# A change to a kernel

A Trainium2 kernel in raw Bass. Each change is traced through the code before it is run; then its result is given, and at the end why.

## The inputs

From the reference program:

~~~python
kernel_name = 'mk_flamingo_gated_d1_seqx_r8_34ac9a'
~~~

The reference program's inputs, by name, type and shape:

~~~text
x: float32 [16, 128, 256]
ctx_2048: float32 [16, 128, 256]
g_xattn: float32 [1]
g_ffn: float32 [1]
L0_xattn_ssm_kernel: float32 [16, 256]
L0_xattn_D: float32 [16]
L0_ffn_w_norm: float32 [256]
L0_ffn_w_router: float32 [256, 32]
L0_ffn_w_gate: float32 [32, 256, 176]
L0_ffn_w_up: float32 [32, 256, 176]
L0_ffn_w_down: float32 [32, 176, 256]
L0_ffn_sw_gate: float32 [256, 704]
L0_ffn_sw_up: float32 [256, 704]
L0_ffn_sw_down: float32 [704, 256]
L0_ffn_w_shared_gate: float32 [256, 1]
~~~

## The kernel

This version passes the check below. Parts that the changes do not touch are left out, as marked.

~~~python
from contextlib import ExitStack
import concourse.bass as bass
from concourse import mybir
F32 = mybir.dt.float32
F32R = mybir.dt.float32r
BF16 = mybir.dt.bfloat16
U32 = mybir.dt.uint32
ALU = mybir.AluOpType
ACT = mybir.ActivationFunctionType
AX = mybir.AxisListType
P = 128
B, S, L = 16, 128, 256
HD = 8
H = S // HD
G, GB = 4, 4
NP_ = H // 2
E, K, F = 32, 4, 176
FC = F // 2
CAP = 128
FS = 704
NF = FS // P
FR = FS - NF * P
NJ = NF + 1
ROW = L + E + 1
NW = E + 2
NR = E + 1
U = 8
ACCR = B * S + CAP
KPAD = 384
KVR = 8
HPARTS = 4
TILES_AT = [[4, 5], [6], [7, 8], [9], [10, 11], [12], [13, 14], [15]]
FAR = 1.0e6
LN_EPS, RMS_EPS = 1e-5, 1e-6
def flamingo_block(nc, x, ctx_in, g_xattn, g_ffn, ssm_kernel, ssm_D, w_norm, w_router, w_gate, w_up,
                   w_down, sw_gate, sw_up, sw_down, w_shared_gate, out):
    scratch_k = nc.dram_tensor("kernel_padded", [H, KPAD], F32).ap()
    buf = nc.dram_tensor("dispatched", [E * CAP, ROW], F32).ap()
    accs = [nc.dram_tensor(f"expert_sum{i}", [ACCR, L], F32).ap() for i in range(2)]
    with ExitStack() as stack:
        def sb(name, shape, dt=F32):
            return stack.enter_context(nc.sbuf_tensor(name, shape, dt))
        def ps(name, shape):
            return stack.enter_context(nc.psum_tensor(name, shape, F32))
        def sem(name):
            return stack.enter_context(nc.semaphore(name))
        x_sb = sb("x_sb", [P, B, L])
        KT, QT, TTN, KVN = 4096, 4096, H * L, KVR * 2 * GB * 2 * 48
        WGU, WD = 2 * 2 * F, 2 * L
        WR = 4
        e_split = [U * WGU, WR * WGU, 2 * 2 * CAP, 2 * 2 * CAP]
        e_rest = [U * WD, U * ROW, 2 * F, 2 * F, 2 * 2 * CAP, U * L]
        ARENA = max(KT + QT + TTN + KVN, sum(e_split) + sum(e_rest))
        with nc.sbuf_tensor("arena", [P, ARENA], F32) as arena:
# ... lines 55 to 61 left out
        TT = arena[:, KT + QT:KT + QT + TTN].rearrange("m (h l) -> m h l", h=H)
# ... lines 63 to 78 left out
        Z = sb("Z", [P, 2, 16, HD, HD])
        oT = sb("oT", [P, 2 * GB, S])
        LO, HI = 0, 1
        def split(name, shape, more=0):
            with nc.sbuf_tensor(name + "_raw", [P, shape[0] * shape[1] + more], F32) as raw:
                pass
            low = sb(name + "_low", [P] + shape, F32R)
            high = sb(name + "_high", [P] + shape, F32R)
            return raw, (low, high)
# ... lines 88 to 102 left out
        lg = sb("lg", [P, GB, NR])
        ident = sb("ident", [P, P])
        flip = sb("flip", [P, P])
        tri = sb("tri", [P, P], BF16)
# ... lines 107 to 134 left out
        M = sb("M", [P, GB, E], BF16)
# ... lines 136 to 142 left out
        def f32(ap):
            return ap.bitcast(F32)
        Y = ps("Y", [P, 4, 512])
        pg = ps("pg", [P, 512])
        pu = ps("pu", [P, 512])
        pd = ps("pd", [P, 2, L])
        pm = ps("pm", [P, 512])
        down_bank = [pd[:], pg[:].rearrange("p (b l) -> p b l", b=2)]
        tbank = [pg[:], pu[:], pd[:].rearrange("p a l -> p (a l)"), pm[:]]
        Y0 = Y[:, 0:2, :].rearrange("p a (b l) -> p (a b) l", l=L)
        Y1 = Y[:, 2:4, :]
        names = """send_open wait_held ker_in gate_in wr_in wr_ready wn_in sw_in swd_in w_high w_low kpad_out buf_init acc_init
            out_done consts ident_ready kp_zero kp_ready z_ready tanh_done stats_ready rq_ready powed q_ready tr1_done
# ... lines 156 to 170 left out
        CREDIT = 2
        AHEAD, AHEAD_G = 4, 5
        def done(e):
            return e + (CREDIT + 1)
        def free(e):
            return e + (CREDIT - 1)
        def s_done(n):
            return n + 2
        def s_free(n):
            return n + 1
        TAIL = 2
        def sum_of(u, last):
            return u % 2 if not last or u < U - TAIL else 0
        def added(k):
            return 16 * k + 16
# ... lines 186 to 188 left out
        def _(sp):
# ... lines 190 to 192 left out
            def load_x(g):
                sp.dma_start(x_sb[:, GB * g:GB * g + GB, :],
                             x[GB * g:GB * g + GB].rearrange("b s l -> s b l")).then_inc(x_sem[g], 16)
# ... lines 196 to 230 left out
            def gu_weights(e, slot):
                sp.dma_start(wgu_raw[:, slot, :, 0:F], w_gate[bass.ds(e, 1)].rearrange("o (p c) f -> p (o c) f", c=2)).then_inc(gu_sem[slot], 16)
                sp.dma_start(wgu_raw[:, slot, :, F:2 * F], w_up[bass.ds(e, 1)].rearrange("o (p c) f -> p (o c) f", c=2)).then_inc(gu_sem[slot], 16)
            def d_weights(e, slot):
                sp.dma_start(wd[0:FC, slot, :, :], w_down[bass.ds(e, 1)].rearrange("o (p c) f -> p (o c) f", c=2)).then_inc(wd_sem[slot], 16)
# ... lines 236 to 243 left out
            FIRST = 2
            def refill(i, us):
                for u in us:
                    sp.wait_ge(s["e_gu"], done(U * i + (u - U)))
                    gu_weights(i * U + u, u % U)
            refill(1, range(FIRST))
            def e_step(i, u, last=False):
                if not last or u + FIRST < U:
                    refill(i, [u + FIRST])
                sp.wait_ge(s["e_y"], done(U * i + (u - U)))
                d_weights(i * U + u, u)
                sp.wait_ge(s["e_yout"], done(U * i + (u - U)))
                sp.dma_start(xe[:, u, :], buf[bass.ds((i * U + u) * CAP, CAP), :]).then_inc(xe_sem[u], 16)
# ... lines 257 to 259 left out
            for u in range(U):
                e_step(E // U - 1, u, True)
            sp.wait_ge(add_sem[1], added(ALL1))
            for i in range(2 * G):
# ... lines 264 to 272 left out
        def _(pool):
            step = [0]
            def link(ins):
                step[0] += 1
                ins.then_inc(s["pool_step"], 1)
                pool.wait_ge(s["pool_step"], step[0])
            link(pool.memset(kp, 0.0))
            pool.sem_inc(s["kp_zero"], 1)
            link(pool.memset(ident[:], 0.0))
            link(pool.affine_select(out=ident[:], in_=ident[:], compare_op=ALU.not_equal, fill=1.0, base=0,
                                    pattern=[[-1, P]], channel_multiplier=1))
            pool.sem_inc(s["ident_ready"], 1)
# ... lines 285 to 288 left out
            def rsqrt(dst_, src_, sem_, n):
                pool.tensor_tensor(dst_, src_, neg_half[:, 0:n], ALU.pow).then_inc(sem_, 1)
# ... lines 291 to 295 left out
            def query_scales(g):
                pool.wait_ge(s["stats_ready"], g + 1)
                rsqrt(rq[:, GB * g:GB * g + GB], vq[:, GB * g:GB * g + GB], s["rq_ready"], GB)
# ... lines 299 to 304 left out
            link(pool.affine_select(out=tri[:], in_=ones[:], compare_op=ALU.is_gt, fill=0.0, base=0,
                                    pattern=[[1, P]], channel_multiplier=-1))
            link(pool.iota(iota_e[:], pattern=[[1, E]], base=0, channel_multiplier=0, allow_small_or_imprecise_dtypes=True))
            link(pool.iota(slot0[:], pattern=[[CAP, E]], base=0, channel_multiplier=0, allow_small_or_imprecise_dtypes=True))
            link(pool.iota(tok[:], pattern=[[S, B]], base=0, channel_multiplier=1, allow_small_or_imprecise_dtypes=True))
            link(pool.memset(carry[:], 0.0))
            pool.sem_inc(s["consts"], 1)
            def products(g, p):
                k = kT[:, bass.ds(g, 1), p].rearrange("m o e i -> m (o e) i")
                o = kv[:, p % KVR].rearrange("m e (a r t) -> m e a r t", a=3, r=4)
                for blk, (lo, hi) in enumerate(((0, 0), (0, 4), (4, 4))):
                    i0 = k[:, :, lo:lo + 4].rearrange("m e (r t) -> m e r t", t=1).broadcast_to([P, 16, 4, 4])
                    i1 = k[:, :, hi:hi + 4].rearrange("m e (t r) -> m e t r", t=1).broadcast_to([P, 16, 4, 4])
                    ins = pool.tensor_tensor(o[:, :, blk], i0, i1, ALU.mult)
                ins.then_inc(s["kv_ready"], 1)
# ... lines 320 to 325 left out
            def send(g):
                pool.wait_ge(s["dst_ready"], g + 1)
                pool.wait_ge(s["rows_ready"], g + 1)
                pool.sem_inc(s["send_open"], 1)
                for b in range(GB):
                    for k in range(K):
                        pool.indirect_dma_start(buf, bass.IndirectOffsetOnAxis(ap=dsu[:, b * K + k:b * K + k + 1], axis=0),
                                                rows[:, b, :], None, bounds_check=last_slot, oob_is_err=False
                                                ).then_inc(disp_sem, 16)
            def scales(g):
                pool.wait_ge(s["x1_ready"], g + 1)
                for i in (1, 0):
                    rsqrt(rs[:, i], vs[:, i], s["powed"], GB)
            def act_low(gs, js):
                for j in js:
                    w = min(P, FS - j * P)
                    pool.wait_ge(s["act_high"], NJ * gs + j + 1)
                    pool.tensor_tensor(act[LO][0:w, j, :], act_raw[0:w, j, :], f32(act[HI][0:w, j, :]), ALU.subtract
                                       ).then_inc(s["act_low"], 1)
            def next_products(g, first, end):
                for p in range(first, end):
                    pool.wait_ge(s["conv_done"], NP_ * g + p + 1)
                    products(g + 1, p)
            pool.wait_ge(s["k_evac"], 2 * GB)
            next_products(0, 0, NP_ // 2)
            def low(ready, low_, raw, high):
                pool.wait_ge(s["w_high"], ready)
                pool.tensor_tensor(low_, raw, f32(high), ALU.subtract).then_inc(s["w_low"], 1)
# ... lines 354 to 375 left out
            def low(i, u):
                pool.wait_ge(s["e_high"], U * i + u + 1)
                pool.tensor_tensor(wgu_low[:, u, 1, :], wgu_raw[:, u, 1, :], f32(wgu_high[:, u % WR, 1, :]), ALU.subtract
                                   ).then_inc(s["e_low1"], 1)
            for u in range(AHEAD_G):
                low(0, u)
            def add(i, u, first=False, last=False):
                a = sum_of(u, last)
                k = U // 2 * i + u // 2
                if last and u >= U - TAIL:
                    k = U // 2 * i + u - (U - TAIL) // 2
                pool.wait_ge(s["e_yout"], done(U * i + u))
# ... lines 388 to 390 left out
                pool.indirect_dma_start(accs[a], bass.IndirectOffsetOnAxis(ap=ide[:, u:u + 1], axis=0),
                                        ye[:, u, :], None, compute_op=ALU.add, bounds_check=last_row
                                        ).then_inc(add_sem[a], 16)
                if not last or u + AHEAD_G < U:
                    low(i + (u + AHEAD_G) // U, (u + AHEAD_G) % U)
            for u in range(U):
# ... lines 397 to 400 left out
            for u in range(U):
                add(E // U - 1, u, last=True)
        @block.scalar
        def _(act_e):
            def evac_inputs(t):
                g, b = t // GB, t % GB
                act_e.wait_ge(s["tr1_done"], t + 1)
                act_e.activation(kT[:, g].rearrange("m p (c b h) i -> m c p b (h i)", c=2, b=GB)[:, :, :, b],
                                 tbank[b][:, 0:2 * P].rearrange("m (c p r) -> m c p r", c=2, p=NP_), ACT.Copy
                                 ).then_inc(s["k_evac"], 1)
                act_e.activation(qT[:, g].rearrange("m p (h c b) i -> m c (p h) b i", c=2, b=GB)[:, :, :, b],
                                 tbank[b][:, 2 * P:4 * P].rearrange("m (c h i) -> m c h i", c=2, i=HD), ACT.Copy
                                 ).then_inc(s["q_evac"], 1)
# ... lines 414 to 421 left out
            def silu_chunk(gs, j):
                act_e.wait_ge(s["gate_done"], NJ * gs + j + 1)
                act_e.wait_ge(s["act_ready"], s_free(NJ * gs + j))
                if j < NF:
                    ins = act_e.activation(silu_s[:], pg[:], ACT.Silu)
                else:
                    ins = act_e.activation(silu_s[P - FR:P, :], pg[0:FR, :], ACT.Silu)
                ins.then_inc(s["silu_done"], 1)
            def act_high(gs, j):
                w = min(P, FS - j * P)
                act_e.wait_ge(s["act_ready"], s_done(NJ * gs + j))
                act_e.activation(act[HI][0:w, j, :], act_raw[0:w, j, :], ACT.Copy).then_inc(s["act_high"], 1)
            def shared_parts(gs):
                for j in range(NJ):
                    silu_chunk(gs, j)
                    act_high(gs, j)
            def xn_parts(g):
                for c in range(2):
                    act_e.wait_ge(s["xn_tr"], 2 * g + c + 1)
                    act_e.activation(xnT[HI][:, c], Y1[:, c, :], ACT.Copy,
                                     scale=wn[:, c:c + 1]).then_inc(s["xnT_high"], 1)
            def base_rows(g):
                act_e.wait_ge(s["base_coef"], g + 1)
                for b in range(GB):
                    xb = x_sb[:, bass.ds(g * GB + b, 1), :].rearrange("p o l -> p (o l)")
                    ins = act_e.activation(xb, xb, ACT.Identity, bias=bb[:, b:b + 1], scale=ba[:, b:b + 1])
                ins.then_inc(s["base_ready"], 1)
            def exps(g):
                act_e.wait_ge(s["topk_ready"], g + 1)
                for b in range(GB):
                    act_e.activation(ex[:, b, :], lg[:, b, 0:E], ACT.Exp, bias=nmx[:, b:b + 1],
                                     accum_out=esum[:, b:b + 1])
                act_e.activation(ez[:], lg[:, :, E], ACT.Exp, scale=-1.0).then_inc(s["exp_done"], 1)
            act_e.wait_ge(s["wr_ready"], 1)
            act_e.activation(wr[HI][:], wr_raw, ACT.Copy).then_inc(s["w_high"], 1)
            for t in range(GB, B):
                evac_inputs(t)
            act_e.wait_ge(s["sw_in"], 64)
            for c in range(2):
                act_e.activation(swgu[HI][:, c], swgu_raw[:, c], ACT.Copy).then_inc(s["w_high"], 1)
            act_e.wait_ge(s["swd_in"], 32)
            act_e.activation(swd[HI][:, 0:NF], swd_raw[:, 0:NF], ACT.Copy).then_inc(s["w_high"], 1)
            act_e.activation(swd[HI][0:FR, NF], swd_raw[0:FR, NF], ACT.Copy).then_inc(s["w_high"], 1)
            act_e.sem_inc(s["silu_done"], 1)
            act_e.wait_ge(s["gate_in"], 32)
            act_e.activation(tg[:], gates[:], ACT.Tanh).then_inc(s["tanh_done"], 1)
            act_e.wait_ge(s["wn_in"], 16)
            xn_parts(0)
            base_rows(0)
            exps(0)
            with act_e.Fori(1, G) as g:
                shared_parts(g - 1)
                xn_parts(g)
                base_rows(g)
                exps(g)
            def high(i, u):
                act_e.wait_ge(gu_sem[u], 32 * i + 32)
                act_e.activation(wgu_high[:, u % WR], wgu_raw[:, u], ACT.Copy).then_inc(s["e_high"], 1)
            for u in range(WR - 1):
                high(0, u)
            shared_parts(G - 1)
            def e_xT(e, u):
                act_e.wait_ge(s["e_tr"], e + 1)
                act_e.wait_ge(s["e_gu"], free(e))
                for c in range(2):
                    ins = act_e.activation(xeT[HI][:, u % 2, c, :], Y[:, 2 + u % 2, c * P:(c + 1) * P], ACT.Copy,
                                           scale=wn[:, c:c + 1])
                ins.then_inc(s["e_xT_high"], 1)
            def e_step(i, u, last=False):
                e = U * i + u
                if not last or u + 1 < U:
                    e_xT(e + 1, (u + 1) % U)
                act_e.wait_ge(s["e_gu"], done(e))
                act_e.wait_ge(s["e_act"], free(e))
                act_e.activation(sge[:, u % 2, :], Y[:, u % 2, 0:F], ACT.Silu).then_inc(s["e_silu"], 1)
                if not last or u + WR - 1 < U:
                    high(i + (u + WR - 1) // U, (u + WR - 1) % U)
            e_xT(0, 0)
            with act_e.Fori(0, E // U - 1) as i:
                for u in range(U):
                    e_step(i, u)
            for u in range(U):
                e_step(E // U - 1, u, True)
        @block.vector
        def _(dve):
            def chain(base):
                n = [0]
                def link(ins):
                    n[0] += 1
                    ins.then_inc(s["dve_step"], 1)
                    dve.wait_ge(s["dve_step"], base + n[0])
                link.n = n
                return link
            def x_tile(g, b):
                return x_sb[:, bass.ds(g * GB + b, 1), :].rearrange("p o l -> p (o l)")
            for n in ("act_ready", "down_used"):
                dve.sem_inc(s[n], 1)
            link0 = chain(0)
            dve.wait_ge(s["ker_in"], 32)
            dve.tensor_tensor(kp[:, P - 1:P], kp[:, P - 1:P], d_sb[:], ALU.add).then_inc(s["kp_ready"], 1)
            def q_stats(g):
                dve.wait_ge(x_sem[g], 16)
                for b in range(GB * g, GB * g + GB):
                    ins = dve.bn_stats(st6[:, b, :], x_sb[:, b, :])
                link0(ins)
                for b in range(GB * g, GB * g + GB):
                    ins = dve.bn_aggr(mvq[:, b, :], st6[:, b, :])
                link0(ins)
                dve.tensor_scalar(vq[:, GB * g:GB * g + GB], mvq[:, GB * g:GB * g + GB, 1], LN_EPS, None, ALU.add
                                  ).then_inc(s["stats_ready"], 1)
            def query(t):
                dve.wait_ge(s["rq_ready"], t // GB + 1)
                if t >= GB:
                    dve.wait_ge(s["tr1_done"], t - GB + 1)
                dve.tensor_scalar(q_st[:, t % GB, :], x_sb[:, t, :], mvq[:, t, 0:1], rq[:, t:t + 1],
                                  ALU.subtract, ALU.mult).then_inc(s["q_ready"], 1)
            q_stats(0)
            for t in range(GB):
                query(t)
            q_stats(1)
            for t in range(GB, 2 * GB):
                query(t)
            for g in range(2, G):
                q_stats(g)
            n0 = link0.n[0]
            def mult(g, p):
                if p >= 2 or not (isinstance(g, int) and g == 0):
                    dve.wait_ge(s["o_ready"], NP_ * g + (p - 1))
                dve.wait_ge(s["conv_done"], NP_ * g + p + 1)
                y = Y[:, 2 * (p % 2):2 * (p % 2) + 2, :].rearrange("l a (e n) -> l (a e) n", n=64)[:, :, 0:48]
                y = y.rearrange("l e (a r t) -> l e a r t", a=3, r=4)
                q = qT[:, bass.ds(g, 1), p].rearrange("l o e i -> l (o e) i")
                qs = [q[:, :, 4 * i:4 * i + 4] for i in range(2)]
                z = Z[:, p % 2]
                dve.tensor_tensor(z[:, :, 0:4, 0:4], y[:, :, 0],
                                  qs[0].rearrange("l e (r t) -> l e r t", r=1).broadcast_to([P, 16, 4, 4]), ALU.mult)
                dve.tensor_tensor(z[:, :, 4:8, 0:4].rearrange("l e t r -> l e r t"), y[:, :, 1],
                                  qs[0].rearrange("l e (r t) -> l e r t", t=1).broadcast_to([P, 16, 4, 4]), ALU.mult)
                dve.tensor_tensor(z[:, :, :, 4:8], y[:, :, 1:3].rearrange("l e a r t -> l e (a r) t"),
                                  qs[1].rearrange("l e (r t) -> l e r t", r=1).broadcast_to([P, 16, 8, 4]), ALU.mult
                                  ).then_inc(s["y_used"], 1)
            def reduce(g, p):
                dve.wait_ge(s["y_used"], NP_ * g + p + 1)
                dve.tensor_reduce(oT[:, :, 2 * HD * p:2 * HD * (p + 1)].rearrange("l e (a j) -> l a e j", a=2),
                                  Z[:, p % 2].rearrange("l (a e) j t -> l a e j t", a=2), AX.X, ALU.add).then_inc(s["o_ready"], 1)
            def act_chunk(gs, j):
                dve.wait_ge(s["silu_done"], s_done(NJ * gs + j))
                if j < NF:
                    dve.wait_ge(s["up_done"], NF * gs + j + 1)
                    ins = dve.tensor_tensor(act_raw[:, j, :], silu_s[:], pu[:], ALU.mult)
                else:
                    ins = dve.tensor_tensor(act_raw[0:FR, j, :], silu_s[P - FR:P, :], pg[P - FR:P, :], ALU.mult)
                ins.then_inc(s["act_ready"], 1)
            def act_low(gs, j):
                w = min(P, FS - j * P)
                dve.wait_ge(s["act_high"], NJ * gs + j + 1)
                dve.tensor_tensor(act[LO][0:w, j, :], act_raw[0:w, j, :], f32(act[HI][0:w, j, :]), ALU.subtract
                                  ).then_inc(s["act_low"], 1)
            def down_evac(gs, half):
                dve.wait_ge(s["down_done"], 2 * gs + half + 1)
                dve.wait_ge(s["base_ready"], gs + 1)
                for b in range(2 * half, 2 * half + 2):
                    ins = dve.scalar_tensor_tensor(out=x_tile(gs, b), in0=down_bank[half][:, b % 2, :], scalar=sgf[:, b:b + 1],
                                                   in1=x_tile(gs, b), op0=ALU.mult, op1=ALU.add)
                ins.then_inc(s["down_used"], 1)
            NL = 23
            def tokens(g, shared, last=False):
                link = chain(n0 + NL * g)
                if shared:
                    act_chunk(g - 1, 3)
                dve.wait_ge(s["oT_done"], g + 1)
                for b in range(GB):
                    ins = dve.scalar_tensor_tensor(out=x_tile(g, b), in0=Y0[:, b, :], scalar=tg[:, 0:1],
                                                   in1=x_tile(g, b), op0=ALU.mult, op1=ALU.add)
                link(ins)
                dve.sem_inc(s["wait_held"], 1)
                for b in range(GB):
                    ins = dve.bn_stats(st6[:, b, :], x_tile(g, b))
                link(ins)
                dve.sem_inc(s["wait_held"], 1)
                for b in range(GB):
                    ins = dve.bn_aggr(mv[:, b, :], st6[:, b, :])
                link(ins)
                dve.tensor_scalar(vs[:, 1], mv[:, :, 1], 1.0 + RMS_EPS, RMS_EPS * LN_EPS, ALU.mult, ALU.add)
                dve.tensor_scalar(vs[:, 0], mv[:, :, 1], LN_EPS, None, ALU.add).then_inc(s["x1_ready"], 1)
                if shared:
                    act_chunk(g - 1, 4)
                dve.wait_ge(disp_sem, 16 * GB * K * g)
                dve.wait_ge(s["powed"], 2 * g + 1)
                for b in range(GB):
                    ins = dve.tensor_scalar(rows[:, b, 0:L], x_tile(g, b), mv[:, b, 0:1], rs[:, 1, b:b + 1],
                                            ALU.subtract, ALU.mult)
                ins.then_inc(s["xn_ready"], 1)
                if shared:
                    act_chunk(g - 1, 5)
                dve.wait_ge(s["powed"], 2 * g + 2)
                link(dve.tensor_scalar(ba[:], rs[:, 0], tg[:, 1:2], None, ALU.mult))
                link(dve.tensor_tensor(bb[:], ba[:], mv[:, :, 0], ALU.mult))
                link(dve.tensor_scalar(bb[:], bb[:], -1.0, None, ALU.mult))
                link(dve.tensor_scalar(ba[:], ba[:], 1.0, None, ALU.add))
                dve.wait_ge(s["xn_ready"], g + 1)
                dve.sem_inc(s["base_coef"], 1)
                for c in range(2):
                    dve.wait_ge(s["xnT_high"], 2 * g + c + 1)
                    dve.scalar_tensor_tensor(out=xnT[LO][:, c], in0=Y1[:, c, :],
                                             scalar=wn[:, c:c + 1], in1=f32(xnT[HI][:, c]),
                                             op0=ALU.mult, op1=ALU.subtract).then_inc(s["xnT_ready"], 1)
                if not last:
                    mult(g + 1, 0)
                dve.wait_ge(s["lg_done"], g + 1)
                link(dve.tensor_copy(lg[:], pm[:].rearrange("p (b n) -> p b n", b=GB)[:, :, 0:NR]))
                dve.sem_inc(s["wait_held"], 1)
                for b in range(GB):
                    ins = dve.max(mx[:, b, :], lg[:, b, 0:E])
                link(ins)
                dve.tensor_scalar(nmx[:], mx[:, :, 0], -1.0, None, ALU.mult).then_inc(s["topk_ready"], 1)
                for b in range(GB):
                    ins = dve.max_index(ix[:, b, :], mx[:, b, :], lg[:, b, 0:E])
                link(ins)
                link(dve.tensor_copy(ixf[:], ix[:]))
                link(dve.tensor_tensor(oh[:], iota_e[:].rearrange("p (a b e) -> p a b e", a=1, b=1).broadcast_to([P, GB, K, E]),
                                       ixf[:, :, 0:K].rearrange("p b (k e) -> p b k e", e=1).broadcast_to([P, GB, K, E]),
                                       ALU.is_equal))
                with nc.allow_low_precision(reason="sums of zeros and at most one 1"):
                    dve.tensor_reduce(M[:], oh[:].rearrange("p b k e -> p b e k"), AX.X, ALU.add).then_inc(s["m_ready"], 1)
                if not last:
                    mult(g + 1, 1)
                dve.wait_ge(s["exp_done"], g + 1)
                link(dve.reciprocal(esum[:], esum[:]))
                link(dve.tensor_scalar(esum[:], esum[:], tg[:, 1:2], None, ALU.mult))
                for b in range(GB):
                    dve.tensor_scalar(rows[:, b, L:L + E], ex[:, b, :], esum[:, b:b + 1], None, ALU.mult)
                    ins = dve.tensor_copy(rows[:, b, L + E:ROW], tok[:, bass.ds(g * GB + b, 1)])
                ins.then_inc(s["rows_ready"], 1)
                dve.wait_ge(s["rank_done"], g + 1)
                link(dve.tensor_tensor(rk[:], pm[:, 0:GB * E].rearrange("p (b e) -> p b e", b=GB),
                                       carry[:].rearrange("p (b e) -> p b e", b=1).broadcast_to([P, GB, E]), ALU.add))
                dve.tensor_tensor(carry[:], carry[:], pm[:, GB * E:(GB + 1) * E], ALU.add)
                link(dve.tensor_scalar(ge[:], rk[:], float(CAP), FAR, ALU.is_ge, ALU.mult))
                link(dve.tensor_tensor(rk[:], rk[:], slot0[:].rearrange("p (b e) -> p b e", b=1).broadcast_to([P, GB, E]), ALU.add))
                link(dve.tensor_tensor(rk[:], rk[:], ge[:], ALU.add))
                link(dve.tensor_tensor(pk[:], oh[:], rk[:].rearrange("p b (k e) -> p b k e", k=1).broadcast_to([P, GB, K, E]), ALU.mult))
                link(dve.tensor_reduce(dst[:], pk[:], AX.X, ALU.add))
                dve.tensor_copy(dsu[:], dst[:].rearrange("p b k -> p (b k)")).then_inc(s["dst_ready"], 1)
                if shared:
                    down_evac(g - 1, 0)
                    down_evac(g - 1, 1)
                link(dve.tensor_scalar(ez[:], ez[:], 1.0, None, ALU.add))
                link(dve.reciprocal(ez[:], ez[:]))
                link(dve.tensor_scalar(sgf[:], ez[:], tg[:, 1:2], None, ALU.mult))
                assert link.n[0] == NL, link.n[0]
            dve.wait_ge(s["consts"], 1)
            dve.wait_ge(s["q_evac"], GB)
            for p in range(NP_):
                mult(0, p)
                if p:
                    reduce(0, p - 1)
                for t in TILES_AT[p]:
                    if t + GB < B:
                        query(t + GB)
            reduce(0, NP_ - 1)
            dve.wait_ge(s["q_evac"], B)
            dve.wait_ge(s["tanh_done"], 1)
            tokens(0, False)
            def group(g, last):
                reduce(g, 0)
                for p in range(2, NP_):
                    mult(g, p)
                    reduce(g, p - 1)
                    if p % 2 == 0:
                        act_chunk(g - 1, p // 2 - 1)
                reduce(g, NP_ - 1)
                tokens(g, True, last)
            def low(i, u):
                dve.wait_ge(s["e_high"], U * i + u + 1)
                dve.tensor_tensor(wgu_low[:, u, 0, :], wgu_raw[:, u, 0, :], f32(wgu_high[:, u % WR, 0, :]), ALU.subtract
                                  ).then_inc(s["e_low0"], 1)
            with dve.Fori(1, G - 1) as g:
                group(g, False)
            group(G - 1, True)
            for j in range(NJ):
                act_chunk(G - 1, j)
                act_low(G - 1, j)
            for n in ("e_act", "e_aT", "e_yout"):
                dve.sem_inc(s[n], CREDIT)
            for u in range(AHEAD - 1):
                low(0, u)
            dve.sem_inc(s["e_xT"], CREDIT)
            def xT_low(e, u):
                dve.wait_ge(s["e_xT_high"], e + 1)
                for c in range(2):
                    ins = dve.scalar_tensor_tensor(out=xeT[LO][:, u % 2, c, :], in0=Y[:, 2 + u % 2, c * P:(c + 1) * P],
                                                   scalar=wn[:, c:c + 1], in1=f32(xeT[HI][:, u % 2, c, :]),
                                                   op0=ALU.mult, op1=ALU.subtract)
                ins.then_inc(s["e_xT"], 1)
            down_evac(G - 1, 0)
            xT_low(0, 0)
            xT_low(1, 1)
            down_evac(G - 1, 1)
            def e_act(e, u):
                dve.wait_ge(s["e_silu"], e + 1)
                dve.wait_ge(s["e_atr"], free(e))
                dve.tensor_tensor(ae[:, u % 2, :], sge[:, u % 2, :], Y[:, u % 2, F:2 * F], ALU.mult).then_inc(s["e_act"], 1)
            def e_aT(e, u):
                dve.wait_ge(s["e_atr"], done(e))
                dve.wait_ge(s["e_y"], free(e))
                dve.tensor_copy(aeT[:, u % 2], (pg, pu)[u % 2][0:FC, 0:2 * CAP].rearrange("f (c n) -> f c n", c=2)
                                ).then_inc(s["e_aT"], 1)
            def e_yout(i, u, first):
                e = U * i + u
                if not first:
                    dve.wait_ge(add_sem[u % 2], added(U // 2 * i + (u // 2 - U // 2)))
                dve.wait_ge(s["e_y"], done(e))
                dve.tensor_copy(ide[:, u:u + 1], xe[:, u, ROW - 1:ROW])
                dve.tensor_scalar(ye[:, u, :], (pd[:, 0, :], pm[:, 0:L])[u % 2], xe[:, u, bass.ds(e + L, 1)], None,
                                  ALU.mult).then_inc(s["e_yout"], 1)
            def e_step(i, u, first=False, last=False):
                e = U * i + u
                if not last or u + 3 < U:
                    xT_low(e + 3, u + 3)
                if not last or u + 2 < U:
                    e_act(e + 2, u + 2)
                if not last or u + 1 < U:
                    e_aT(e + 1, u + 1)
                e_yout(i, u, first)
                if not last or u + AHEAD < U:
                    low(i + (u + AHEAD) // U, (u + AHEAD) % U)
            e_act(0, 0)
            low(0, AHEAD - 1)
            xT_low(2, 2)
            e_act(1, 1)
            e_aT(0, 0)
            for u in range(U):
                e_step(0, u, first=True)
            with dve.Fori(1, E // U - 1) as i:
                for u in range(U):
                    e_step(i, u)
            for u in range(U):
                e_step(E // U - 1, u, last=True)
            def add_sum(i, part, sem_):
                dve.wait_ge(sem_, 16)
                xs = x_sb[:, 2 * i:2 * i + 2, :]
                return dve.tensor_tensor(xs, xs, part[:, i], ALU.add)
            for i in range(2 * G):
                ins = add_sum(i, sum1, facc1[i])
            ins.then_inc(s["sum1_added"], 1)
            dve.wait_ge(s["sum1_added"], 1)
            for i in range(2 * G):
                add_sum(i, sum0, facc0[i]).then_inc(s["fin_add"], 1)
        @block.tensor
        def _(pe):
            pe.wait_ge(s["ident_ready"], 1)
            def input_transposes(t):
                b = t % GB
                pe.wait_ge(ctx_sem[b], 16 * (t // GB + 1))
                pe.wait_ge(s["q_ready"], t + 1)
                if t >= GB:
                    pe.wait_ge(s["q_evac"], t - GB + 1)
                for c in range(2):
                    pe.transpose(tbank[b][:, c * P:(c + 1) * P], ctx_st[:, b, c * P:(c + 1) * P], ident[:])
                for c in range(2):
                    ins = pe.transpose(tbank[b][:, (2 + c) * P:(3 + c) * P], q_st[:, b, c * P:(c + 1) * P], ident[:])
                ins.then_inc(s["tr1_done"], 1)
            for t in range(GB):
                input_transposes(t)
            for n in range(8):
                if n % (8 // HPARTS) == 0:
                    pe.wait_ge(hankel_sem[n // (8 // HPARTS)], 16)
                if n >= 4:
                    pe.wait_ge(s["tt_ready"], n - 3)
                pe.matmul(Y[:, n % 4, :], flip[:], hankel[:, 2 * n:2 * n + 2, :].rearrange("m h l -> m (h l)"),
                          start=True, stop=True).then_inc(s["flip_done"], 1)
            def conv(g, p, first=False):
                pe.wait_ge(s["kv_ready"], NP_ * g + p + 1)
                if p >= 2:
                    pe.wait_ge(s["y_used"], NP_ * g + p - 1)
                elif not first:
                    pe.wait_ge(s["x1_ready"], g) if p == 0 else pe.wait_ge(s["xnT_ready"], 2 * g)
                for hh in range(2):
                    h = 2 * p + hh
                    yv = Y[:, 2 * (p % 2) + hh, :].rearrange("l (c b n) -> l c b n", c=2, b=GB)[:, :, :, 0:48]
                    kvv = kv[:, p % KVR].rearrange("m (c b h) n -> m c b h n", c=2, b=GB)[:, :, :, hh]
                    pe.matmul(yv[:, 0], TT[:, h, 0:P], kvv[:, 0], start=True, stop=True)
                    pe.matmul(yv[:, 1], TT[:, h, P:L], kvv[:, 0], start=True, stop=False)
                    ins = pe.matmul(yv[:, 1], TT[:, h, 0:P], kvv[:, 1], start=False, stop=True)
                ins.then_inc(s["conv_done"], 1)
            PARTS = ((HI, HI), (HI, LO), (LO, HI))
            def split_product(out_, operands):
                n = len(PARTS) * len(operands)
                for k in range(n):
                    if k % len(PARTS) == 0:
                        lhsT, rhs = operands[k // len(PARTS)]()
                    a, b = PARTS[k % len(PARTS)]
                    ins = pe.matmul(out_, lhsT(a), rhs(b), start=(k == 0), stop=(k == n - 1))
                return ins
            def columns(w, c, o):
                return lambda: ((lambda part: w[part][:, c, o:o + P]), (lambda part: xnT[part][:, c, :]))
            def gate_up(gs, j):
                pe.wait_ge(s["silu_done"], s_free(NJ * gs + j))
                pe.wait_ge(s["xnT_ready"], 2 * gs + 2)
                if j == 0:
                    pe.wait_ge(s["act_ready"], s_free(NJ * gs))
                    pe.wait_ge(s["down_used"], s_free(2 * gs))
                first = j * P if j < NF else 2 * NF * P
                split_product(pg[:], [columns(swgu, c, first) for c in range(2)]).then_inc(s["gate_done"], 1)
                if j < NF:
                    pe.wait_ge(s["act_ready"], s_free(NJ * gs + j))
                    split_product(pu[:], [columns(swgu, c, (NF + j) * P) for c in range(2)]).then_inc(s["up_done"], 1)
            def down(gs, half):
                pe.wait_ge(s["act_low"], NJ * gs + NJ - 1)
                if half == 0:
                    pe.wait_ge(s["down_used"], s_free(2 * gs))
                for b in range(2 * half, 2 * half + 2):
                    def chunk(j):
                        if b == 2 * half and j == NJ - 1:
                            pe.wait_ge(s["act_low"], NJ * gs + NJ)
                        w = min(P, FS - j * P)
                        return (lambda part: act[part][0:w, j, b * S:(b + 1) * S]), (lambda part: swd[part][0:w, j, :])
                    ins = split_product(down_bank[half][:, b % 2, :], [lambda j=j: chunk(j) for j in range(NJ)])
                ins.then_inc(s["down_done"], 1)
            def out_tr(g):
                pe.wait_ge(s["o_ready"], NP_ * g + NP_)
                for b in range(GB):
                    for c in range(2):
                        ins = pe.transpose(Y0[:, b, c * P:(c + 1) * P], oT[:, c * GB + b, :], ident[:])
                ins.then_inc(s["oT_done"], 1)
            def xn_transposes(g):
                pe.wait_ge(s["xn_ready"], g + 1)
                for c in range(2):
                    for b in range(GB):
                        ins = pe.transpose(Y1[:, c, b * S:(b + 1) * S], rows[:, b, c:L:2], ident[:])
                    ins.then_inc(s["xn_tr"], 1)
            def logits(g):
                pe.wait_ge(s["xnT_ready"], 2 * g + 2)
                for b in range(GB):
                    ins = split_product(pm[:, b * P:b * P + NW], [
                        lambda c=c: ((lambda part: xnT[part][:, c, b * S:(b + 1) * S]), (lambda part: wr[part][:, c, :]))
                        for c in range(2)])
                ins.then_inc(s["lg_done"], 1)
            def rank(g):
                pe.wait_ge(s["m_ready"], g + 1)
                for b in range(GB):
                    o = pm[:, b * E:(b + 1) * E]
                    pe.matmul(o, tri[:], M[:, b, :], start=True, stop=(b == 0))
                    for a in range(b):
                        pe.matmul(o, ones[:], M[:, a, :], start=False, stop=(a == b - 1))
                for a in range(GB):
                    ins = pe.matmul(pm[:, GB * E:(GB + 1) * E], ones[:], M[:, a, :], start=(a == 0), stop=(a == GB - 1))
                ins.then_inc(s["rank_done"], 1)
            pe.wait_ge(s["tt_ready"], 8)
            for p in range(NP_):
                conv(0, p, True)
                for t in TILES_AT[p]:
                    input_transposes(t)
            pe.wait_ge(s["consts"], 1)
            out_tr(0)
            xn_transposes(0)
            conv(1, 0)
            pe.wait_ge(s["w_low"], 1)
            logits(0)
            conv(1, 1)
            rank(0)
            pe.wait_ge(s["w_low"], 5)
            def group(g, last):
                for p in range(2, NP_):
                    conv(g, p)
                    if p % 2 == 0:
                        gate_up(g - 1, p // 2 - 1)
                gate_up(g - 1, 3)
                out_tr(g)
                for j in range(4, NJ):
                    gate_up(g - 1, j)
                xn_transposes(g)
                if not last:
                    conv(g + 1, 0)
                logits(g)
                if not last:
                    conv(g + 1, 1)
                    rank(g)
                down(g - 1, 0)
                if last:
                    rank(g)
                down(g - 1, 1)
            with pe.Fori(1, G - 1) as g:
                group(g, False)
            group(G - 1, True)
            for j in range(NJ):
                gate_up(G - 1, j)
            down(G - 1, 0)
            for n in ("e_gu", "e_atr", "e_y"):
                pe.sem_inc(s[n], CREDIT)
            def x_tr(e, i, u):
                pe.wait_ge(xe_sem[u], 16 * i + 16)
                pe.wait_ge(s["e_xT"], free(e))
                for c in range(2):
                    ins = pe.transpose(Y[:, 2 + u % 2, c * P:(c + 1) * P], xe[:, u, c:L:2], ident[:])
                ins.then_inc(s["e_tr"], 1)
            def gate_up_e(e, i, u):
                pe.wait_ge(s["e_low0"], e + 1)
                pe.wait_ge(s["e_low1"], e + 1)
                pe.wait_ge(s["e_xT"], done(e))
                pe.wait_ge(s["e_act"], free(e))
                w = (wgu_low[:, u], wgu_high[:, u % WR])
                split_product(Y[:, u % 2, 0:2 * F],
                              [lambda c=c: ((lambda part: xeT[part][:, u % 2, c, :]), (lambda part: w[part][:, c, :]))
                               for c in range(2)]).then_inc(s["e_gu"], 1)
            def a_tr(e, u):
                pe.wait_ge(s["e_act"], done(e))
                pe.wait_ge(s["e_aT"], free(e))
                for c in range(2):
                    ins = pe.transpose((pg, pu)[u % 2][0:FC, c * CAP:(c + 1) * CAP], ae[:, u % 2, c:F:2], ident[:])
                ins.then_inc(s["e_atr"], 1)
            def down_e(e, i, u):
                pe.wait_ge(wd_sem[u], 16 * i + 16)
                pe.wait_ge(s["e_aT"], done(e))
                pe.wait_ge(s["e_yout"], free(e))
                for c in range(2):
                    ins = pe.matmul((pd[:, 0, :], pm[:, 0:L])[u % 2], aeT[:, u % 2, c, :], wd[0:FC, u, c, :],
                                    start=(c == 0), stop=(c == 1))
                ins.then_inc(s["e_y"], 1)
            def at(i, u):
                return U * i + u, i + u // U, u % U
            def e_step(i, u, last):
                for ahead, part in ((3, x_tr), (2, gate_up_e)):
                    if not last or u + ahead < U:
                        part(*at(i, u + ahead))
                if not last or u + 1 < U:
                    a_tr(at(i, u + 1)[0], (u + 1) % U)
                down_e(*at(i, u))
            x_tr(*at(0, 0))
            x_tr(*at(0, 1))
            gate_up_e(*at(0, 0))
            down(G - 1, 1)
            x_tr(*at(0, 2))
            gate_up_e(*at(0, 1))
            pe.wait_ge(s["down_used"], s_done(2 * G - 1))
            a_tr(0, 0)
            with pe.Fori(0, E // U - 1) as i:
                for u in range(U):
                    e_step(i, u, False)
            for u in range(U):
                e_step(E // U - 1, u, True)
_INS = ['x', 'ctx_2048', 'g_xattn', 'g_ffn', 'L0_xattn_ssm_kernel', 'L0_xattn_D', 'L0_ffn_w_norm', 'L0_ffn_w_router',
        'L0_ffn_w_gate', 'L0_ffn_w_up', 'L0_ffn_w_down', 'L0_ffn_sw_gate', 'L0_ffn_sw_up', 'L0_ffn_sw_down',
        'L0_ffn_w_shared_gate']
def kernel(**inputs):
    import numpy as _np
    import concourse.bacc as _bacc
    from concourse import mybir as _mybir
    from concourse.bass_utils import run_bass_kernel_spmd as _run
    nc = _bacc.Bacc("TRN2", target_bir_lowering=False, num_devices=1)
    arrays, args = {}, []
    for name in _INS:
        a = _np.ascontiguousarray(inputs[name])
        arrays[f"in_{name}_dram"] = a
        args.append(nc.dram_tensor(f"in_{name}_dram", a.shape, _mybir.dt.from_np(a.dtype), kind="ExternalInput").ap())
    args.append(nc.dram_tensor("out_0_dram", (B, S, L), F32, kind="ExternalOutput").ap())
    flamingo_block(nc, *args)
    r = _run(nc, [arrays], core_ids=[0])
    return r.results[0]["out_0_dram"]
~~~

## The check

Each version is built for the chip and then run in the instruction-level simulator with its race detector on. The run must end, and the outputs must be finite and agree with the reference within bounds. A version can fail by a data race, a semaphore race, a deadlock, NaN or inf, wrong values, a read of memory that it has not written, or a refusal by the build. The simulator fills memory that was never written with NaN and refuses most reads of bytes that still belong to an earlier tile.

## Change 1, to the kernel above

~~~diff
--- before.py
+++ after.py
@@ -646,6 +646,8 @@
                     dve.tensor_reduce(M[:], oh[:].rearrange("p b k e -> p b e k"), AX.X, ALU.add).then_inc(s["m_ready"], 1)
                 if not last:
                     mult(g + 1, 1)
+                if shared:
+                    down_evac(g - 1, 0)
                 dve.wait_ge(s["exp_done"], g + 1)
                 link(dve.reciprocal(esum[:], esum[:]))
                 link(dve.tensor_scalar(esum[:], esum[:], tg[:, 1:2], None, ALU.mult))
@@ -664,7 +666,6 @@
                 link(dve.tensor_reduce(dst[:], pk[:], AX.X, ALU.add))
                 dve.tensor_copy(dsu[:], dst[:].rearrange("p b k -> p (b k)")).then_inc(s["dst_ready"], 1)
                 if shared:
-                    down_evac(g - 1, 0)
                     down_evac(g - 1, 1)
                 link(dve.tensor_scalar(ez[:], ez[:], 1.0, None, ALU.add))
                 link(dve.reciprocal(ez[:], ez[:]))
@@ -845,6 +846,9 @@
                     for c in range(2):
                         ins = pe.transpose(Y0[:, b, c * P:(c + 1) * P], oT[:, c * GB + b, :], ident[:])
                 ins.then_inc(s["oT_done"], 1)
+            def keep_warm(n):
+                for _ in range(n):
+                    pe.matmul(Y1[:, 1, 3 * P:], ident[:], ident[:], start=True, stop=True)
             def xn_transposes(g):
                 pe.wait_ge(s["xn_ready"], g + 1)
                 for c in range(2):
@@ -875,6 +879,7 @@
                     input_transposes(t)
             pe.wait_ge(s["consts"], 1)
             out_tr(0)
+            keep_warm(0)
             xn_transposes(0)
             conv(1, 0)
             pe.wait_ge(s["w_low"], 1)
@@ -891,16 +896,16 @@
                 out_tr(g)
                 for j in range(4, NJ):
                     gate_up(g - 1, j)
+                keep_warm(12)
                 xn_transposes(g)
                 if not last:
                     conv(g + 1, 0)
+                keep_warm(0)
                 logits(g)
                 if not last:
                     conv(g + 1, 1)
-                    rank(g)
                 down(g - 1, 0)
-                if last:
-                    rank(g)
+                rank(g)
                 down(g - 1, 1)
             with pe.Fori(1, G - 1) as g:
                 group(g, False)
~~~

### Trace

1. Hunks in order.
   - DVE `tokens`: `down_evac(g - 1, 0)` moves from after `dst_ready` to before the `exp_done` wait. It touches `down_done`, `base_ready`, `down_used`, bank `pd`, `sgf` and `x_tile`.
   - PE: new `keep_warm(n)`, fp32 matmuls of `ident` into `Y1[:, 1, 3 * P:]`, which is Y bank 3, columns 384..511.
   - PE prologue: `keep_warm(0)`.
   - PE `group`: `keep_warm(12)` before `xn_transposes(g)`, and `keep_warm(0)` before `logits`.
   - PE `group`: `rank(g)` now always sits between the two `down` calls.

2. Legality of the warm matmul. `ident` is F32 [128,128] in SBUF, and the output is 128 fp32 columns inside one 2 KiB bank, 384+128=512. `ident` is covered by `pe.wait_ge(s["ident_ready"], 1)`. `keep_warm(0)` emits nothing.

3. Does another engine still use bank 3 when the warm matmuls run? Its earlier readers are `mult(g, p)` for odd p, the last being p=7. `reduce(g, 7)` waits `y_used` at 8g+8 before raising `o_ready`. The preceding `out_tr(g)` on PE waits `o_ready` at 8g+8, so for g=1 it needs 16, reached only after `mult(1,7)` has completed. For g=2 the value is 24, and for g=3 it is 32.

4. Within the groups, the other readers of bank 3 are ACT `xn_parts` and the DVE low part. For g-1 they finished before `conv(g, 1)`, which waits `xnT_ready` at 2g. For g, ACT waits `xn_tr` at 2g+1, raised by transposes queued behind the warm matmuls. The bank is quiet in that window. DVE's `oT_done` reads use Y0, banks 0 and 1, and `act_chunk` uses `pg` and `pu`.

5. Could the twelve writes spoil a result? The b=3, c=1 transpose rewrites columns 384..511 later on the same queue. The Trainium skill's PSUM page states that matmuls start and complete in program order, so PSUM writes land in issue order. `start=True` clears the flags of bank 3 only, and no accumulation group is open there: `conv(g,7)` has closed and `conv(g+1,1)` opens later. No partial sum is lost.

6. Moved `down_evac(g-1,0)`, its operands. `sgf` for g-1 comes from the last `link` of `tokens(g-1)`, which waits for its own step; the rewrite in `tokens(g)` stays behind both evacuations. `x_tile(g-1, b)` needs `base_ready` at g, produced by ACT `base_rows(g-1)`. The evacuation has no `link`, so `NL` stays 23.

7. Can the new order wait on itself? For g=1, DVE waits `down_done` at 1 before consuming `rank_done`. PE had the old order `rank(g)`, `down(g-1,0)`; both now follow `conv(g+1,1)`. `down(0,0)` needs `act_low` 5, then 6, and `down_used` at 1, the initial increment. `act_low` needs ACT `act_high`, which needs `act_ready` up to 7; DVE ran `act_chunk(0,5)` before this point. `conv(2,1)` needs `xnT_ready` 4, also raised earlier. PE reaches `down` without anything DVE issues later.

8. Pool is the remaining party. `dst_ready` at g+1 now depends on `act_low(g-1, 5)`, so Pool must issue that before `send(g)`. Pool's loop is left out. In the old last group, `down(g-1,0)` already preceded `rank(g)`, giving the same dependency there; the printed text does not show whether the loop trips share the order. This stays a residual risk, not a finding.

9. Middle trip g=2: `down(1,0)` waits `down_used` at 3, that is the initial one plus both evacuations of group 0 in `tokens(1)`. Evacuation (1,0) waits `down_done` 3. Last trip g=3: `down(2,0)` waits 5 and its evacuation waits `down_done` 5. On PE the last group's order is unchanged apart from the warm matmuls.

10. Banks after moving `rank`. It writes `pm` after `m_ready`, which follows the linked `lg` copy from `pm`. While DVE reads `pd`, PE writes `pm` in `rank` and `pg` in `down(g-1,1)`. The last `pg` reader, `act_chunk(g-1,5)`, is covered by `act_low`. The next `logits(g+1)` waits `xnT_ready` at 2g+4, whose DVE instructions come after the `link` on `rk` and the later linked operations following the `carry` read of `pm`.

11. `down_used` rises earlier, but `gate_up(g,0)` waits for 2g+1, which still requires evacuation (g-1,1). Neither bank is released early.

12. Weighing: no printed line yields a fault. The riskiest new access is the warm write to bank 3, closed by `pe.wait_ge(s["o_ready"], NP_ * g + NP_)`. A hang through Pool's unseen order is the only residual. The forecast is a pass.

Verdict before the run: it passes the check (chance of passing: 86 in 100).

### Result

The version passed the check.

## Why change 1 passed

A near version failed with a data race:

~~~text
PsumBankConflict: PSUM bank conflict (core 0): PE WRITE(pm) and the earlier Activation READ(pm) both use PSUM bank 7, partitions 0-31, and nothing orders them: the earlier instruction is Activation instruction #42 and engine PE is only synchronized with Activation instructions through #34.
Prior Instruction I-1076 : ACT Activation out=[dt.float32@arena_set+7192:[[19144, 128], [32, 2], [64, 16], [1, 8]]] in=[dt.float32@pm_set+256:[[512, 128], [1, 256]], 0, 1, 0] func=ActivationFunctionType.Copy  update:S[q_evac]++1
[cut]
~~~

From that version to this one:

~~~diff
--- before.py
+++ after.py
@@ -647,4 +647,6 @@
                 if not last:
                     mult(g + 1, 1)
+                if shared:
+                    down_evac(g - 1, 0)
                 dve.wait_ge(s["exp_done"], g + 1)
                 link(dve.reciprocal(esum[:], esum[:]))
@@ -665,5 +667,4 @@
                 dve.tensor_copy(dsu[:], dst[:].rearrange("p b k -> p (b k)")).then_inc(s["dst_ready"], 1)
                 if shared:
-                    down_evac(g - 1, 0)
                     down_evac(g - 1, 1)
                 link(dve.tensor_scalar(ez[:], ez[:], 1.0, None, ALU.add))
@@ -848,5 +849,5 @@
             def keep_warm(n):
                 for _ in range(n):
-                    pe.matmul(pm[:, 3 * P:], ident[:], ident[:], start=True, stop=True)
+                    pe.matmul(Y1[:, 1, 3 * P:], ident[:], ident[:], start=True, stop=True)
             def xn_transposes(g):
                 pe.wait_ge(s["xn_ready"], g + 1)
@@ -879,5 +880,5 @@
             pe.wait_ge(s["consts"], 1)
             out_tr(0)
-            keep_warm(24)
+            keep_warm(0)
             xn_transposes(0)
             conv(1, 0)
@@ -900,12 +901,10 @@
                 if not last:
                     conv(g + 1, 0)
-                keep_warm(4)
+                keep_warm(0)
                 logits(g)
                 if not last:
                     conv(g + 1, 1)
-                    rank(g)
                 down(g - 1, 0)
-                if last:
-                    rank(g)
+                rank(g)
                 down(g - 1, 1)
             with pe.Fori(1, G - 1) as g:
~~~

The new writes that could most easily break are the twelve warm matmuls into `Y1[:, 1, 3 * P:]`, Y bank 3. Its earlier reader, `mult(g, 7)`, is finished because `out_tr(g)` waits `pe.wait_ge(s["o_ready"], NP_ * g + NP_)`. The ACT and DVE readers of group g-1's `xnT` were awaited by `conv(g, 1)` through `xnT_ready` at 2g, and the b=3, c=1 transpose later rewrites the columns on the same queue.

The near version aimed at `pm` and called `keep_warm(24)` after `out_tr(0)`. `pm` is `tbank[3]`, which `evac_inputs` reads on ACT. PE's last wait there, for t=15, is `q_evac` at 12, covering t=11. `o_ready` at 8 comes from `reduce(0, 7)`, which DVE issues before `dve.wait_ge(s["q_evac"], B)`. So the t=15 read was unordered. The message names a `q_evac` read of `pm`, #42, with PE synchronized through #34. Eight ACT instructions, two for each of four tiles, fit t=15 after t=11.

Now `keep_warm(0)` emits nothing there. The first later write of `pm`, in `logits(0)`, comes after `xn_ready`, which DVE raises only beyond that `q_evac` wait. The rule, from the message and the PSUM skill page: two engines on one bank and quadrant need an order.

On a chip. No chip run of this version is shown, and a pass in the simulator leaves that open.

The trace in hindsight. The forecast was right. Steps 3 and 4 decided it: `o_ready` at 16, 24 and 32 for g=1, 2, 3 covers the DVE readers of bank 3, and `xnT_ready` at 2g the others. Step 8 left Pool's loop open because those lines are not printed; the pass settles for the simulator that no hang follows from `dst_ready` now depending on `act_low(g-1, 5)`. The trace noted that the prologue call emits nothing, but did not examine the `tbank` readers, which this version does not need.

To carry over. When filler matmuls are added, list every tensor alias of the target bank and find, for each other engine's last read, the wait that PE has already passed at that point; the prologue's evacuations need this as much as the loop's.
